# A change to a kernel

A Trainium2 kernel in raw Bass. Each change is traced through the code before it is run; then its result is given, and at the end why.

## The inputs

From the reference program:

~~~python
kernel_name = 'mk_flamingo_gated_d2_seqx_r8_d88a8e'
~~~

The reference program's inputs, by name, type and shape:

~~~text
x: float32 [4, 256, 256]
ctx_1024: float32 [4, 256, 128]
mask_BxS2_bf1: bool [4, 256]
g_xattn: float32 [2]
g_ffn: float32 [2]
L0_xattn_in_proj_w: float32 [256, 128]
L0_xattn_conv_w: float32 [256, 1, 4]
L0_xattn_conv_b: float32 [256]
L0_xattn_x_proj_w: float32 [40, 256]
L0_xattn_dt_proj_w: float32 [256, 8]
L0_xattn_dt_proj_b: float32 [256]
L0_xattn_A_log: float32 [256, 16]
L0_xattn_D: float32 [256]
L0_ffn_c_fc: float32 [256, 1024]
L0_ffn_c_proj: float32 [256, 1024]
L1_xattn_Wq: float32 [256, 2048]
L1_xattn_Wk: float32 [128, 1024]
L1_xattn_Wv: float32 [128, 1024]
L1_xattn_Wo: float32 [2048, 256]
L1_ffn_gate_w: float32 [64, 256]
L1_ffn_w_gate: float32 [64, 256, 128]
L1_ffn_w_up: float32 [64, 256, 128]
L1_ffn_w_down: float32 [64, 128, 256]
~~~

## The kernel

This version passes the check below. Parts that the changes do not touch are left out, as marked.

~~~python
from contextlib import ExitStack
import concourse.bass as bass
from concourse import mybir
F32 = mybir.dt.float32
BF16 = mybir.dt.bfloat16
U32 = mybir.dt.uint32
U8 = mybir.dt.uint8
ALU = mybir.AluOpType
ACT = mybir.ActivationFunctionType
AX = mybir.AxisListType
P = 128
NB, L, DM = 4, 256, 256
NT = NB * L // P
T = NB * L
DC = 128
ND = 2
NST, NTAP, RANK = 16, 4, 8
NPROJ = RANK + 2 * NST
HID = 1024
NH, NKV, HD = 16, 8, 128
NE, TOPK, CAP, FE = 64, 8, 128, 128
REC = DM + 2 * TOPK + 1
EPS = 1e-5
# ... lines 24 to 27 left out
WCOLS = NSLOT * SLOTW
KVCOL = WCOLS - 2 * NKV * T
def wait(eng, sem, value):
# ... lines 31 to 37 stand in the diff
            for lag, fn in stages:
                t = s - lag
                if 0 <= t < count:
                    fn(t, t % unroll, t // unroll, t)
# ... lines 42 to 48 stand in the diff
                for base in range(head, end, 1)[:unroll]:
                    for lag, fn in stages:
                        r = (base - lag) % unroll
                        fn(i * unroll + (base - lag), r, i + (base - lag - r) // unroll, base - lag)
        at = end
    straight(range(count, count + depth))
def flamingo_kernel(
    nc, x, ctx_tokens, mask, g_xattn, g_ffn, in_proj_w, conv_w, conv_b, x_proj_w, dt_proj_w, dt_proj_b,
    A_log, D_skip, c_fc, c_proj, Wq, Wk, Wv, Wo, gate_w, w_gate, w_up, w_down, out,
):
    stack = ExitStack()
    with stack:
        sem = lambda name: stack.enter_context(nc.semaphore(name))
        sbuf = lambda name, shape, dt=F32: stack.enter_context(nc.sbuf_tensor(name, shape, dt))
        NREC = NE * CAP
        xg_dram = nc.dram_tensor("dispatched", [NREC + T * TOPK, REC], F32, kind="Internal").ap()
        yk_dram = nc.dram_tensor("expert_out", [T * TOPK + NREC, DM], F32, kind="Internal").ap()
        ident = sbuf("ident", [P, P])
        identb = sbuf("identb", [P, P], BF16)
        tri = sbuf("tri", [P, P])
        ones = sbuf("ones", [P, P])
        iota_e = sbuf("iota_e", [P, NE])
# ... lines 71 to 76 stand in the diff
        xres = sbuf("xres", [P, NT, DM])
        gateT = sbuf("gateT", [P, ND, NE])
        weights = sbuf("weights", [P, WCOLS])
        kT = weights[:, KVCOL:KVCOL + NKV * T].rearrange("p (j t) -> p j t", j=NKV)
        vS = weights[:, KVCOL + NKV * T:WCOLS].rearrange("p (s c) -> p s c", s=NT)
        NTMP = 23000
        NTAIL = 2700
        tmp = sbuf("tmp", [P, NTMP])
        def carver(area, size):
            at = [0]
# ... lines 87 to 94 left out
        v2 = lambda ap, a: ap.rearrange("p (a b) -> p a b", a=a)
# ... lines 96 to 156 left out
        stf, mvf, rsf, sml, wsc = ft(16), ft(8), ft(4), ft(16), ft(16)
        tail = carver(tmp[:, NTMP - NTAIL:NTMP], NTAIL)
        xT = v2(tail(ND * T), ND)
# ... lines 160 to 192 stand in the diff
        hh = v2(ra(2 * FE), 2)
        hT = v2(ra(2 * CAP), 2)
        ysb = v2(ra(8 * DM), 8)
        wsl = v2(ra(8), 8)
        msc = v2(ra(8 * 2), 8)
        junk = v2(ra(2 * 16), 2)
        row = v2(ra(8, U32), 8)
        yall = v2(weights[:, 0:4 * TOPK * DM], 4)
        ysum = v2(ra(2 * DM), 2)
        initrec = sbuf("initrec", [P, REC])
        zeros = sbuf("zeros", [P, 1024])
        ps = stack.enter_context(nc.psum_tensor("ps", [P, 8 * 512], F32))
        bank = lambda k, n=1: ps[:, 512 * k:512 * (k + n)]
# ... lines 206 to 212 stand in the diff
        ctxT_ps, smallT_ps, ctxT_sb, smallT_sb = sem("ctxT_ps"), sem("smallT_ps"), sem("ctxT_sb"), sem("smallT_sb")
        xin_ps, upad_sb, conv_done, u_sb = sem("xin_ps"), sem("upad_sb"), sem("conv_done"), sem("u_sb")
        xdbl_ps, xdbl_sb, split_done, stacked = sem("xdbl_ps"), sem("xdbl_sb"), sem("split_done"), sem("stacked")
# ... lines 216 to 223 left out
        dve_chain, pool_chain = sem("dve_chain"), sem("pool_chain")
# ... lines 225 to 234 left out
        mask_done = sem("mask_done")
        q_ps, q_sb, vb_done = sem("q_ps"), sem("q_sb"), sem("vb_done")
        s_ps, smax_done, nm_done, exp_done, rc_done = (sem("s_ps"), sem("smax_done"), sem("nm_done"),
                                                       sem("exp_done"), sem("rc_done"))
# ... lines 239 to 249 stand in the diff
        xgT_ps, xgT_sb, gu_ps, sil_done, h_done = (sem("xgT_ps"), sem("xgT_sb"), sem("gu_ps"), sem("sil_done"),
                                                   sem("h_done"))
        hT_ps, hT_sb, yd_ps, ysb_done = sem("hT_ps"), sem("hT_sb"), sem("yd_ps"), sem("ysb_done")
        msc1, msc2, msc3, row_done = sem("msc1"), sem("msc2"), sem("msc3"), sem("row_done")
        scatter_go = sem("scatter_go")
# ... lines 255 to 261 stand in the diff
            sp.dma_start(in_n, in_proj_w.rearrange("(e p) c -> p e c", p=P)).then_inc(ld_ctx, 16)
            sp.dma_start(xres[:, :, :], x.rearrange("b (h p) d -> p (b h) d", p=P)).then_inc(ld_x, 16)
            sp.dma_start(xp_n[0:NPROJ, :], x_proj_w).then_inc(ld_small, 16)
            sp.dma_start(dtp_n, dt_proj_w.rearrange("(e p) r -> p e r", p=P)).then_inc(ld_small, 16)
            sp.dma_start(gate_n[0:NE, :], gate_w).then_inc(ld_small, 16)
# ... lines 267 to 271 left out
            sp.wait_ge(consts, NCONST)
            sp.wait_ge(pool_chain, 6)
            sp.dma_start(xg_dram[0:NREC, :].rearrange("(e c) f -> c e f", c=CAP),
                         initrec[:, :].unsqueeze(1).to_broadcast([P, NE, REC])).then_inc(init_done, 16)
            ykz = yk_dram[0:T * TOPK, :].rearrange("(p i r) d -> p i (r d)", p=P, r=4)
            sp.dma_start(ykz, zeros[:, :].unsqueeze(1).to_broadcast([P, T * TOPK // P // 4, 4 * DM])
                         ).then_inc(init_done, 16)
            sp.wait_ge(kv_sb, 32)
            sp.wait_ge(conv_done, 2)
            for w, src in enumerate((c_fc, c_proj)):
                sp.dma_start(v2(wraw[:, w], ND), src.rearrange("(c p) h -> p c h", p=P)).then_inc(ld_mlp, 16)
            def load_experts(e, slot, signal):
                dst = weights[:, bass.ds(slot * SLOTW, 2 * SLOTW)]
                gu = dst[:, 0:4 * DM].rearrange("p (w g f) -> p w g f", g=2, f=FE)
                for g, w in enumerate((w_gate, w_up)):
                    sp.dma_start(gu[:, :, g, :], w[bass.ds(e, 2)].rearrange("a (c p) f -> p (a c) f", p=P)
# ... lines 288 to 318 stand in the diff
            sp.wait_ge(init_done, 32)
            sp.wait_ge(dispatched, 16 * NT * TOPK)
            def load_xg(t, r, q, low):
# ... lines 322 to 326 left out
                src = xg_dram[bass.ds(t * CAP, 2 * CAP), :].rearrange("(a p) f -> p a f", p=P)
                sp.dma_start(xg[:, r:r + 2, :], src).then_inc(xg_ld[r // 2], 16)
# ... lines 329 to 351 left out
        def _(pool):
# ... lines 353 to 375 left out
            pool.memset(sel.bitcast(F32), 0.0).then_inc(pool_chain, 1)
            for n in range(3):
                pool.wait_ge(pool_chain, 2 + n)
                pool.affine_select(out=selv, in_=selv, compare_op=ALU.not_equal, fill=1.0,
                                   base=-(RANK + n * NPROJ), pattern=[[-1, 2 * NST], [0, P]],
                                   channel_multiplier=1).then_inc(pool_chain, 1)
            pool.wait_ge(pool_chain, 5)
            pool.wait_ge(u_sb, 2)
            for e in range(ND):
                pool.memset(dA[:, e].rearrange("p (b l) -> p b l", b=NB)[:, :, 0:1], 0.0).then_inc(sel_done, 1)
            pool.memset(ones[:, :], 1.0).then_inc(consts, 1)
            pool.memset(tri[:, :], 1.0).then_inc(consts, 1)
            pool.wait_ge(consts, 8)
            pool.affine_select(out=tri[:, :], in_=tri[:, :], compare_op=ALU.is_gt, fill=0.0, base=0,
                               pattern=[[1, P]], channel_multiplier=-1).then_inc(consts, 1)
            io = dict(allow_small_or_imprecise_dtypes=True)
# ... lines 392 to 397 stand in the diff
            pool.memset(initrec[:, DM + TOPK:REC - 1], 0.0).then_inc(consts, 1)
            pool.memset(initrec[:, REC - 1:REC], -1.0).then_inc(consts, 1)
            pool.memset(zeros[:, :], 0.0).then_inc(pool_chain, 1)
            pool.wait_ge(pool_chain, 6)
            def prods(t, r, q, low):
                for e in range(ND):
# ... lines 404 to 407 left out
                    wait(pool, prod_used, m - 1 if low > 0 or e > 0 else 0)
                    pool.tensor_tensor(prod[:, e], hst[:, e], csb[:, r], ALU.mult).then_inc(prod_done, 1)
            run_steps(pool, NST, 2, [(0, prods)])
            def rstd(src, dst, stats, tmp_count, signal, t):
                pool.wait_ge(stats, t + 1)
                pool.tensor_scalar(dst, src, EPS, None, ALU.add).then_inc(pool_chain, 1)
                tmp_count[0] += 1
                pool.wait_ge(pool_chain, tmp_count[0])
                pool.tensor_tensor(dst, dst, nhalf[:, 0:1], ALU.pow).then_inc(signal, 1)
            chain = [6]
            for s in range(NT + 6):
                if s < NT:
# ... lines 420 to 422 left out
                    rstd(mvf[:, 2 * r + 1:2 * r + 2], rsf[:, r:r + 1], st_done, chain, rstd_done, s)
                if 0 <= s - 2 < NT:
                    t, r = s - 2, (s - 2) % 2
                    pool.wait_ge(relu_done, t + 1)
                    wait(pool, qf_done, t - 1)
                    pool.tensor_tensor(sq[:, r], rl[:, r], rl[:, r], ALU.mult).then_inc(sq_done, 1)
                if 0 <= s - 5 < NT:
                    t, r = s - 5, (s - 5) % 2
# ... lines 431 to 475 stand in the diff
                pool.wait_ge(ysb_done, t + 1)
                pool.sem_inc(scatter_go, 1)
                pool.indirect_dma_start(yk_dram, bass.IndirectOffsetOnAxis(row[:, r], 0), ysb[:, r, :],
                                        None).then_inc(scattered[r % 4], 16)
            run_steps(pool, NE, 8, [(0, scatter)])
        @block.scalar
        def _(act):
# ... lines 483 to 486 left out
            act.activation(aexp, alog, ACT.Exp).then_inc(a_exp, 1)
            for n in range(2):
                act.wait_ge(ctxT_ps, n + 1)
                act.activation(ctxT[:, 512 * n:512 * n + 512], bank(n), ACT.Copy).then_inc(ctxT_sb, 1)
            act.wait_ge(consts, 5)
# ... lines 492 to 501 left out
            for t in range(NT):
                act.activation(zs[:, t], xres[:, t, :], ACT.Silu, bias=nb1[:, t:t + 1],
                               scale=rs1[:, t:t + 1]).then_inc(zs_done, 1)
# ... lines 505 to 530 left out
            def da(t, r, q, low):
                for e in range(ND):
# ... lines 533 to 537 left out
                    act.activation(bl(dA[:, e]), bl(dt[:, e]), ACT.Exp,
                                   scale=aneg[:, e, bass.ds(t, 1)]).then_inc(da_rdy, 1)
# ... lines 540 to 549 left out
            for s in range(NT + 7):
# ... lines 551 to 564 left out
                if 0 <= t < NT:
                    r = t % 2
                    act.wait_ge(r1_done, t + 1)
                    act.activation(xmid[:, r].rearrange("p c t -> p (c t)"), xr1[:, r], ACT.Copy).then_inc(mid_done, 1)
                t = s - 4
                if 0 <= t < NT:
                    r = t % 2
                    act.wait_ge(qT_ps, t + 1)
                    wait(act, o_ps, t - 1)
                    act.activation(qT[:, r].rearrange("p h t -> p (h t)"), bank(6).bitcast(BF16), ACT.Copy).then_inc(qT_sb, 1)
                t = s - 3
                if 0 <= t < NT:
# ... lines 577 to 579 left out
                    wait(act, qb_done, t - 1)
                    act.activation(qf[:, r], sq[:, r], ACT.Identity, bias=wsc[:, 8:9],
                                   scale=sml[:, 8 * r + 3:8 * r + 4]).then_inc(qf_done, 1)
                t = s - 6
# ... lines 584 to 596 stand in the diff
                    act.wait_ge(pn_done, t - 1)
# ... lines 598 to 631 stand in the diff
                    act.wait_ge(gu_ps, t - 1)
                act.activation(xgT[:, r % 2].rearrange("p c t -> p (c t)"), bank(r % 2)[:, 0:DM], ACT.Copy
# ... lines 634 to 639 left out
            def hT_evac(t, r, q, low):
# ... lines 641 to 643 left out
                act.activation(hT[:, r % 2], bank(4 + r % 2)[:, 0:CAP], ACT.Copy).then_inc(hT_sb, 1)
# ... lines 645 to 647 left out
        def _(pe):
            mm = lambda o, a, b, s, e, **k: pe.matmul(o, a, b, start=s, stop=e, **k)
# ... lines 650 to 753 left out
            for s in range(NT + 7):
# ... lines 755 to 776 left out
                if 0 <= t < NT:
                    r = t % 2
                    pe.wait_ge(qb_done, t + 1)
                    wait(pe, qT_sb, t)
# ... lines 781 to 785 left out
                    wait(pe, x2_done, t)
                    for h in range(HID // P):
                        ins = mm(bank(7)[:, 0:DM], qT[:, r, h], w2T[:, h], h == 0, h == HID // P - 1)
                    ins.then_inc(o_ps, 1)
                t = s - 6
                if 0 <= t < NT:
                    r = t % 2
                    pe.wait_ge(xn3_done, t + 1)
                    wait(pe, xT3_sb, t)
# ... lines 795 to 819 stand in the diff
                for a in range(2):
                    for c in range(2):
# ... lines 822 to 879 stand in the diff
                    pe.wait_ge(xgT_sb, t - 1)
                for c in range(ND):
                    ins = pe.transpose(bank(r % 2)[:, c * P:(c + 1) * P], xg[:, r, c * P:(c + 1) * P], ident[:, :])
# ... lines 883 to 885 left out
            def gate_up(t, r, q, low):
# ... lines 887 to 891 left out
                at = pair_at(t, r, low) + r % 2 * 2 * DM
# ... lines 893 to 912 left out
        def _(dve):
            chain = [0]
            def link(ins):
                chain[0] += 1
                ins.then_inc(dve_chain, 1)
                dve.wait_ge(dve_chain, chain[0])
# ... lines 919 to 940 left out
            for e in range(ND):
# ... lines 942 to 944 left out
                for j in range(NTAP - 1):
                    ins = dve.scalar_tensor_tensor(out=cav(e), in0=tap(e, j), scalar=cw[:, e, j:j + 1], in1=cav(e),
# ... lines 947 to 995 left out
            for b in range(NB):
                dve.wait_ge(yT_ps, b + 1)
                xv = xres[:, 2 * b:2 * b + 2, :].rearrange("p a d -> p (a d)")
# ... lines 999 to 1014 left out
            for s in range(NT + 7):
# ... lines 1016 to 1062 left out
                if 0 <= t < NT:
                    r = t % 2
                    dve.wait_ge(o_ps, t + 1)
                    dve.scalar_tensor_tensor(out=xres[:, t, :], in0=bank(7)[:, 0:DM], scalar=sml[:, 8 * r + 4:8 * r + 5],
                                             in1=xres[:, t, :], op0=ALU.mult, op1=ALU.add).then_inc(x2_done, 1)
                t = s - 5
                if 0 <= t < NT:
                    r = t % 2
                    dve.wait_ge(x2_done, t + 1)
                    link(dve.bn_stats(st3[:, 8 * r:8 * r + 6], xres[:, t, :]))
                    dve.bn_aggr(mv3[:, 2 * r:2 * r + 2], st3[:, 8 * r:8 * r + 6]).then_inc(st3_done, 1)
                    dve.wait_ge(rstd3_done, t + 1)
                    wait(dve, xT3_ps, t - 1)
                    dve.tensor_scalar(xn3[:, r], xres[:, t, :], mv3[:, 2 * r:2 * r + 1], rs3[:, r:r + 1],
                                      ALU.subtract, ALU.mult).then_inc(xn3_done, 1)
            dve.wait_ge(ld_mask, 16)
# ... lines 1079 to 1169 stand in the diff
                me = iota_e[:, bass.ds(t, 1)]
                dve.wait_ge(xg_ld[r // 2], 16 * (q + 1))
                if low >= 8:
# ... lines 1173 to 1176 left out
                dve.scalar_tensor_tensor(out=junk[:, ru, 0:8], in0=top_i, scalar=me, in1=top_w, op0=ALU.is_equal,
                                         op1=ALU.mult, accum_out=wsl[:, r]).then_inc(msc1, 1)
                dve.scalar_tensor_tensor(out=junk[:, ru, 8:16], in0=top_i, scalar=me, in1=rank1[:, :],
                                         op0=ALU.is_equal, op1=ALU.mult, accum_out=msc[:, r, 0:1]).then_inc(msc1, 1)
# ... lines 1181 to 1224 left out
~~~

## The check

Each version is built for the chip and then run in the instruction-level simulator with its race detector on. The run must end, and the outputs must be finite and agree with the reference within bounds. A version can fail by a data race, a semaphore race, a deadlock, NaN or inf, wrong values, a read of memory that it has not written, or a refusal by the build. The simulator fills memory that was never written with NaN and refuses most reads of bytes that still belong to an earlier tile.

## Change 1, to the kernel above

~~~diff
--- before.py
+++ after.py
@@ -31,7 +31,7 @@
     if isinstance(value, int) and value <= 0:
         return
     eng.wait_ge(sem, value)
-def run_steps(eng, count, unroll, stages, cuts=()):
+def run_steps(eng, count, unroll, stages, cuts=(), first=None):
     depth = max(lag for lag, _ in stages)
     def straight(steps):
         for s in steps:
@@ -42,7 +42,7 @@
     up = lambda n: -(-n // unroll) * unroll
     at = 0
     for end in (*cuts, count):
-        head = min(at + up(depth + (unroll if at == 0 else 0)), end)
+        head = min(first if first is not None else at + up(depth + (unroll if at == 0 else 0)), end)
         straight(range(at, head))
         if head < end:
             with eng.Fori(0, (end - head) // unroll) as i:
@@ -71,6 +71,7 @@
         rank1 = sbuf("rank1", [P, TOPK])
         drop_row = sbuf("drop_row", [P, NT * TOPK])
         empty_row = sbuf("empty_row", [P, NE])
+        tok8 = sbuf("tok8", [P, NT])
         nhalf = sbuf("nhalf", [P, 8])
         gates = sbuf("gates", [P, 4])
         tg = sbuf("tg", [P, 4])
@@ -160,33 +161,36 @@
         xn3 = v2(tail(2 * DM), 2)
         st3, mv3, rs3 = tail(16), tail(8), tail(4)
         ab = carver(tmp, NTMP - NTAIL)
-        vbuf = ab(NB * 2 * HD).rearrange("p (b s d) -> p b s d", b=NB, s=2)
+        vbuf = ab(2 * 2 * HD).rearrange("p (m s d) -> p m s d", m=2, s=2)
         Pn = ab(2 * 512).rearrange("p (r a s) -> p r a s", r=2, a=2)
-        qTh = v2(ab(2 * T), 2)
+        qTh = ab(2 * 2 * L).rearrange("p (m u t) -> p m u t", m=2, u=2)
         sm = ab(2 * 512).rearrange("p (r a s) -> p r a s", r=2, a=2)
         pe_ = ab(2 * 512).rearrange("p (r a s) -> p r a s", r=2, a=2)
         pT = ab(2 * 512).rearrange("p (r a s) -> p r a s", r=2, a=2)
-        attT = ab(4 * L).rearrange("p (b u t) -> p b u t", b=2, u=2)
-        wq_sb = ab(2 * ND * HD).rearrange("p (u c d) -> p u c d", u=2, c=ND)
-        wo_sb = v2(ab(2 * DM), 2)
+        attT = ab(4 * L).rearrange("p (m u t) -> p m u t", m=2, u=2)
+        wq_sb = ab(2 * ND * 2 * HD).rearrange("p (m c d) -> p m c d", m=2, c=ND)
+        wo_sb = v2(ab(NH * DM), NH)
         mx, nm, sume, rc = v2(ab(4), 2), v2(ab(4), 2), v2(ab(4), 2), v2(ab(4), 2)
         mask_sb = ab(NB * L, U8)
         maskb = v2(ab(NB * L), NB)
+        mask_now = ab(L)
         valid = ab(NB)
+        rec = v2(ab(2 * REC), 2)
+        xTr = v2(ab(DM), ND)
+        rp = v2(ab(2 * NE), 2)
+        oh = v2(ab(2 * TOPK * NE), 2)
+        ohp = ab(TOPK * NE)
+        fl = v2(ab(2 * NE), 2)
+        cum = ab(NE)
+        idxu = v2(ab(2 * TOPK, U32), 2)
+        posk = ab(TOPK)
+        locf = ab(TOPK)
+        loc2 = ab(TOPK)
+        loc = v2(ab(2 * TOPK, U32), 2)
+        rst = v2(ab(2 * 6), 2)
+        rmv = v2(ab(2 * 4), 2)
+        rsm = v2(ab(2 * 4), 2)
         ra = carver(tmp, NTMP)
-        rec = v2(ra(NT * REC), NT)
-        xTr = ra(2 * DM).rearrange("p (r c t) -> p r c t", r=2, c=ND)
-        rp = v2(ra(2 * NE), 2)
-        oh = v2(ra(2 * TOPK * NE), 2)
-        ohp = ra(TOPK * NE)
-        fl = v2(ra(2 * NE), 2)
-        cum = v2(ra(NT * NE), NT)
-        idxu = v2(ra(2 * TOPK, U32), 2)
-        posk = ra(TOPK)
-        locf = ra(TOPK)
-        loc2 = ra(TOPK)
-        loc = v2(ra(NT * TOPK, U32), NT)
-        rsm = ra(32)
         xg = v2(ra(8 * REC), 8)
         xgT = ra(2 * DM).rearrange("p (r c t) -> p r c t", r=2, c=ND)
         sil = v2(ra(2 * FE), 2)
@@ -206,7 +210,7 @@
         ld_ctx, ld_small, ld_x, ld_kv = sem("ld_ctx"), sem("ld_small"), sem("ld_x"), sem("ld_kv")
         ld_vec = sem("ld_vec")
         ld_gates, ld_mask, ld_mlp = sem("ld_gates"), sem("ld_mask"), sem("ld_mlp")
-        ld_wq, ld_wo, ld_preA, ld_preB = sem("ld_wq"), sem("ld_wo"), sem("ld_preA"), sem("ld_preB")
+        ld_wo, ld_preA, ld_preB = sem("ld_wo"), sem("ld_preA"), sem("ld_preB")
         init_done = sem("init_done")
         consts, sel_done = sem("consts"), sem("sel_done")
         tanh_done = sem("tanh_done")
@@ -239,11 +243,14 @@
         pn_done, pT_ps, pT_sb, pv_ps, att_sb, ao_ps, x3_done = (sem("pn_done"), sem("pT_ps"), sem("pT_sb"),
                                                                 sem("pv_ps"), sem("att_sb"), sem("ao_ps"), sem("x3_done"))
         rc_raw, smax_go = sem("rc_raw"), sem("smax_go")
+        ld_wq = [sem("ld_wq0"), sem("ld_wq1")]
         st4_done, rstd4_done, rec_done = sem("st4_done"), sem("rstd4_done"), sem("rec_done")
         rT_ps, rT_sb, lg_ps, rmax_done, rexp_done = (sem("rT_ps"), sem("rT_sb"), sem("lg_ps"),
                                                      sem("rmax_done"), sem("rexp_done"))
         fl_done, pos_ps, pos_used, loc_done, dispatched = (sem("fl_done"), sem("pos_ps"), sem("pos_used"),
                                                            sem("loc_done"), sem("dispatched"))
+        route_chain, route_go, rstd4_sum, cum_done, rec_free = (sem("route_chain"), sem("route_go"), sem("rstd4_sum"),
+                                                                sem("cum_done"), sem("rec_free"))
         xg_ld = [sem(f"xg_ld{r}") for r in range(4)]
         w_ld = [sem(f"w_ld{r}") for r in range(4)]
         scattered = [sem(f"scattered{r}") for r in range(4)]
@@ -255,7 +262,11 @@
         yk_ld = [sem(f"yk_ld{r}") for r in range(4)]
         ysum_done, out_done, stored = sem("ysum_done"), sem("out_done"), sem("stored")
         block = stack.enter_context(nc.Block())
-        NCONST = 17
+        NCONST = 18
+        NU = 2 * NKV
+        run_units = lambda eng, stages: run_steps(eng, NB * NU, NU, stages, first=NU)
+        def tile_at(step, h, fn):
+            return step - h, lambda t, r, q, low: fn(h, q, 2 * q + h) if r == h else None
         @block.sync
         def _(sp):
             sp.dma_start(ctxn, ctx_tokens.rearrange("b (h p) c -> p (b h) c", p=P)).then_inc(ld_ctx, 16)
@@ -288,31 +299,21 @@
                                  ).then_inc(signal, 16)
                 sp.dma_start(v2(dst[:, 4 * DM:], 2), w_down[bass.ds(e, 2)].rearrange("a p f -> p a f")
                              ).then_inc(signal, 16)
-            def load_wq(j):
-                wqv = Wq.rearrange("(c p) (h d) -> p h c d", p=P, d=HD)
-                for n in range(2):
-                    src = (wqv[:, 2 * j + n] if isinstance(j, int)
-                           else wqv[:, bass.ds(2 * j + n, 1)].rearrange("p a c d -> p (a c) d"))
-                    sp.dma_start(wq_sb[:, n], src).then_inc(ld_wq, 16)
-            def load_wo(j):
-                src = Wo[bass.ds(j * 2 * HD, 2 * HD), :].rearrange("(u d) n -> d u n", d=HD)
-                sp.dma_start(wo_sb, src).then_inc(ld_wo, 16)
+            wq_cols = Wq.rearrange("(c p) n -> p c n", p=P)
+            def load_wq(t, r, q, low):
+                if r % 2:
+                    return
+                j = r // 2
+                if low >= 4:
+                    sp.wait_ge(q_ps, NKV * q + j - 1)
+                sp.dma_start(wq_sb[:, j % 2], wq_cols[:, :, 2 * j * HD:(2 * j + 2) * HD]).then_inc(ld_wq[j % 2], 16)
             sp.wait_ge(x1_done, NB)
             for e in range(0, PRE, 2):
                 load_experts(e, e, ld_preA)
             sp.wait_ge(x2_done, NT)
-            load_wq(0)
-            load_wo(0)
             sp.dma_start(mask_sb, mask.rearrange("b s -> (b s)").partition_broadcast(P)).then_inc(ld_mask, 16)
-            def next_wq(t, r, j, low):
-                if r == 2:
-                    sp.wait_ge(q_ps, 4 * j + 4)
-                    load_wq(j + 1)
-            def next_wo(t, r, j, low):
-                if r == 7:
-                    sp.wait_ge(ao_ps, 4 * j + 4)
-                    load_wo(j + 1)
-            run_steps(sp, 8 * (NKV - 1), 8, [(0, next_wq), (2, next_wo)])
+            sp.dma_start(wo_sb, Wo.rearrange("(h d) n -> d h n", d=HD)).then_inc(ld_wo, 16)
+            run_units(sp, [(0, load_wq)])
             sp.wait_ge(x3_done, NB * NKV)
             for e in range(PRE, NSLOT, 2):
                 load_experts(e, e, ld_preB)
@@ -392,6 +393,7 @@
             pool.iota(iota_e[:, :], [[1, NE]], base=0, channel_multiplier=0, **io).then_inc(consts, 1)
             pool.iota(rank1[:, :], [[1, TOPK]], base=1, channel_multiplier=0, **io).then_inc(consts, 1)
             pool.iota(drop_row[:, :], [[P, NT * TOPK]], base=NREC, channel_multiplier=1, **io).then_inc(consts, 1)
+            pool.iota(tok8[:, :], [[P * TOPK, NT]], base=-1, channel_multiplier=TOPK, **io).then_inc(consts, 1)
             pool.iota(empty_row[:, :], [[CAP, NE]], base=T * TOPK + 1, channel_multiplier=1, **io).then_inc(consts, 1)
             pool.memset(initrec[:, 0:DM], 0.0).then_inc(consts, 1)
             pool.memset(initrec[:, DM:DM + TOPK], -1.0).then_inc(consts, 1)
@@ -431,45 +433,37 @@
                     if t >= 2:
                         pool.wait_ge(xn3_done, t - 1)
                     rstd(mv3[:, 2 * r + 1:2 * r + 2], rs3[:, r:r + 1], st3_done, chain, rstd3_done, t)
-            def vcopy(j, b):
-                src = (vS[:, 2 * b:2 * b + 2, bass.ds(j * HD, HD)])
-                pool.tensor_copy(vbuf[:, b], src).then_inc(vb_done, 1)
+            def vcopy(t, r, q, low):
+                if r % 2:
+                    return
+                j = r // 2
+                if low >= 4:
+                    pool.wait_ge(pv_ps, t - 2)
+                pool.tensor_copy(vbuf[:, j % 2], vS[:, bass.ds(2 * q, 2), j * HD:(j + 1) * HD]).then_inc(vb_done, 1)
+            def rstd4(h, q, k):
+                pool.wait_ge(st4_done, k + 1)
+                pool.tensor_scalar(rmv[:, h, 2:3], rmv[:, h, 1:2], EPS, None, ALU.add).then_inc(rstd4_sum, 1)
+                pool.wait_ge(rstd4_sum, k + 1)
+                pool.tensor_tensor(rmv[:, h, 2:3], rmv[:, h, 2:3], nhalf[:, 0:1], ALU.pow).then_inc(rstd4_done, 1)
+            def dispatch(ranks):
+                def fn(h, q, k):
+                    pool.wait_ge(loc_done, k + 1)
+                    pool.sem_inc(scatter_go, 1)
+                    for i in ranks:
+                        pool.indirect_dma_start(xg_dram, bass.IndirectOffsetOnAxis(loc[:, h, i:i + 1], 0), rec[:, h, :],
+                                                None).then_inc(dispatched, 16)
+                    if h == 1 and ranks[-1] == TOPK - 1:
+                        pool.wait_ge(dispatched, 16 * 2 * TOPK * (q + 1))
+                        pool.sem_inc(rec_free, 1)
+                return fn
+            third = (range(0, 3), range(3, 6), range(6, TOPK))
             pool.wait_ge(kv_sb, 32)
             pool.wait_ge(x2_done, NT)
-            for b in range(NB):
-                vcopy(0, b)
-            def norm(t, r, j, low):
-                r2 = r % 2
-                pool.wait_ge(rc_done, t + 1)
-                if low >= 2:
-                    pool.wait_ge(pT_ps, t - 1)
-                pool.tensor_tensor(Pn[:, r2], pe_[:, r2], rc[:, r2].unsqueeze(2).to_broadcast([P, 2, L]),
-                                   ALU.mult).then_inc(pn_done, 1)
-            def next_v(t, r, j, low):
-                if r % 2 == 1 and low < 8 * (NKV - 1):
-                    pool.wait_ge(pv_ps, t + 1)
-                    vcopy(j + 1, r // 2)
-            run_steps(pool, 8 * NKV, 8, [(0, norm), (3, next_v)], cuts=(8 * (NKV - 1),))
-            def dispatch(t):
-                pool.wait_ge(loc_done, t + 1)
-                for k in range(TOPK):
-                    pool.indirect_dma_start(xg_dram, bass.IndirectOffsetOnAxis(loc[:, t, k:k + 1], 0), rec[:, t, :],
-                                            None).then_inc(dispatched, 16)
-            for s in range(NT):
-                r = s % 2
-                if s == 0:
-                    pool.wait_ge(x3_done, NB * NKV)
-                    pool.iota(rec[:, :, REC - 1], [[P * TOPK, NT]], base=-1, channel_multiplier=TOPK,
-                              **io).then_inc(pool_chain, 1)
-                    chain[0] += 1
-                if s >= 2:
-                    pool.wait_ge(rec_done, s - 1)
-                rstd(rsm[:, 4 * r + 1:4 * r + 2], rsm[:, 4 * r + 2:4 * r + 3], st4_done, chain, rstd4_done, s)
-                if s == 0:
-                    pool.wait_ge(init_done, 32)
-                if s >= 1:
-                    dispatch(s - 1)
-            dispatch(NT - 1)
+            pool.wait_ge(init_done, 32)
+            pool.sem_inc(rec_free, 1)
+            run_units(pool, [(1, vcopy), tile_at(20, 0, rstd4), tile_at(21, 1, rstd4),
+                             *(tile_at(26 + i, 0, dispatch(third[i])) for i in range(3)),
+                             *(tile_at(29 + i, 1, dispatch(third[i])) for i in range(3))])
             def scatter(t, r, q, low):
                 if low >= 4:
                     pool.wait_ge(scattered[r % 4], 16 * (2 * q + r // 4))
@@ -584,13 +578,15 @@
                 if 0 <= t < NT:
                     act.wait_ge(xT3_ps, t + 1)
                     act.activation(xT[:, :, t * P:(t + 1) * P], v2(bank(1)[:, 0:DM], ND), ACT.Copy).then_inc(xT3_sb, 1)
-            def q_evac(n, j, low):
-                h, uu = n // 2, n % 2
-                act.wait_ge(q_ps, 4 * j + n + 1)
-                if low > 0:
-                    act.wait_ge(s_ps, 8 * j - 8 + 4 * h + 4)
-                act.activation(qTh[:, uu, 512 * h:512 * h + 512], bank(6), ACT.Copy).then_inc(q_sb, 1)
-            def exps(t, r, j, low):
+            def q_evac(t, r, q, low):
+                if r % 2:
+                    return
+                j = r // 2
+                act.wait_ge(q_ps, NKV * q + j + 1)
+                if low >= 4:
+                    act.wait_ge(s_ps, t - 2)
+                act.activation(qTh[:, j % 2].rearrange("p u t -> p (u t)"), bank(6), ACT.Copy).then_inc(q_sb, 1)
+            def exps(t, r, q, low):
                 r2 = r % 2
                 act.wait_ge(nm_done, t + 1)
                 if low >= 2:
@@ -598,34 +594,32 @@
                 for a in range(2):
                     act.activation(pe_[:, r2, a], sm[:, r2, a], ACT.Exp, bias=nm[:, r2, a:a + 1], scale=HD ** -0.5,
                                    accum_out=sume[:, r2, a:a + 1]).then_inc(exp_done, 1)
-            def qs(t, r, j, low):
-                if r in (0, 2):
-                    q_evac(2 + r // 2, j, low - r)
-                elif r in (4, 6) and low < 8 * (NKV - 1):
-                    q_evac(r // 2 - 2, j + 1, 8)
-            def pv_evac(t, r, j, low):
-                b, uu = r // 2, r % 2
+            def norm(t, r, q, low):
+                r2 = r % 2
+                act.wait_ge(rc_done, t + 1)
+                if low >= 2:
+                    act.wait_ge(pT_ps, t - 1)
+                for a in range(2):
+                    ins = act.activation(Pn[:, r2, a], pe_[:, r2, a], ACT.Copy, scale=rc[:, r2, a:a + 1])
+                ins.then_inc(pn_done, 1)
+            def pv_evac(t, r, q, low):
+                j, uu = r // 2, r % 2
                 act.wait_ge(pv_ps, t + 1)
                 if low >= 4:
-                    act.wait_ge(ao_ps, t // 2 - 1 if isinstance(t, int) else 4 * j + b - 1)
-                act.activation(attT[:, b % 2, uu], bank(4 + r % 2)[:, 0:L], ACT.Copy).then_inc(att_sb, 1)
+                    act.wait_ge(ao_ps, NKV * q + j - 1)
+                act.activation(attT[:, j % 2, uu], bank(4)[:, uu * L:(uu + 1) * L], ACT.Copy).then_inc(att_sb, 1)
+            def rT_evac(h, q, k):
+                act.wait_ge(rT_ps, k + 1)
+                if h == 1:
+                    act.wait_ge(lg_ps, k)
+                act.activation(xTr.rearrange("p c t -> p (c t)"), bank(5)[:, 0:DM], ACT.Copy).then_inc(rT_sb, 1)
+            def rexp(h, q, k):
+                act.wait_ge(rmax_done, k + 1)
+                act.activation(rp[:, h], bank(5)[:, DM:DM + NE], ACT.Exp, bias=rsm[:, h, 0:1],
+                               accum_out=rsm[:, h, 1:2]).then_inc(rexp_done, 1)
             act.preload_act_table(ACT.Exp)
-            q_evac(0, 0, 0)
-            q_evac(1, 0, 0)
-            run_steps(act, 8 * NKV, 8, [(0, exps), (0, qs), (1, pv_evac)], cuts=(8 * (NKV - 1),))
-            for s in range(NT + 1):
-                t = s
-                if t < NT:
-                    r = t % 2
-                    act.wait_ge(rT_ps, t + 1)
-                    wait(act, lg_ps, t - 1)
-                    act.activation(xTr[:, r].rearrange("p c t -> p (c t)"), bank(r)[:, 0:DM], ACT.Copy).then_inc(rT_sb, 1)
-                t = s
-                if t < NT:
-                    r = t % 2
-                    act.wait_ge(rmax_done, t + 1)
-                    act.activation(rp[:, r], bank(2 + r)[:, 0:NE], ACT.Exp, bias=rsm[:, 8 + 4 * r:9 + 4 * r],
-                                   accum_out=rsm[:, 9 + 4 * r:10 + 4 * r]).then_inc(rexp_done, 1)
+            run_units(act, [(2, exps), (0, q_evac), (3, pv_evac), (2, norm), tile_at(22, 0, rT_evac),
+                            tile_at(23, 0, rexp), tile_at(24, 1, rT_evac), tile_at(26, 1, rexp)])
             def xgT_evac(t, r, q, low):
                 act.wait_ge(xgT_ps, t + 1)
                 if low >= 2:
@@ -795,25 +789,28 @@
                     for c in range(ND):
                         ins = pe.transpose(bank(1)[:, c * P:(c + 1) * P], xn3[:, r, c * P:(c + 1) * P], ident[:, :])
                     ins.then_inc(xT3_ps, 1)
-            def q_proj(n, j, low):
-                h, uu = n // 2, n % 2
-                pe.wait_ge(ld_wq, 32 * (j + 1))
-                if low > 0 or n > 0:
-                    pe.wait_ge(q_sb, 4 * j + n)
-                for c in range(ND):
-                    ins = mm(bank(6), wq_sb[:, uu, c], xT[:, c, 512 * h:512 * h + 512], c == 0, c == 1)
+            def q_proj(t, r, q, low):
+                if r % 2:
+                    return
+                j = r // 2
+                pe.wait_ge(ld_wq[j % 2], 16 * (NKV // 2 * q + j // 2 + 1))
+                if low >= 2:
+                    pe.wait_ge(q_sb, NKV * q + j)
+                for uu in range(2):
+                    for c in range(ND):
+                        ins = mm(bank(6)[:, uu * L:(uu + 1) * L], wq_sb[:, j % 2, c, uu * HD:(uu + 1) * HD],
+                                 xT[:, c, bass.ds(q * L, L)], c == 0, c == 1)
                 ins.then_inc(q_ps, 1)
-            def scores(t, r, j, low):
-                b, uu = r // 2, r % 2
-                pe.wait_ge(q_sb, 4 * j + 2 * (b // 2) + uu + 1)
+            def scores(t, r, q, low):
+                j, uu = r // 2, r % 2
+                pe.wait_ge(q_sb, NKV * q + j + 1)
                 if low >= 2:
                     pe.wait_ge(smax_done, 2 * t - 2)
                 for a in range(2):
-                    ins = mm(bank(r % 2)[:, a * L:(a + 1) * L], qTh[:, uu, b * L + a * P:b * L + (a + 1) * P],
-                             kT[:, j, b * L:(b + 1) * L] if isinstance(j, int)
-                             else kT[:, bass.ds(j, 1), b * L:(b + 1) * L].rearrange("p a s -> p (a s)"), True, True)
+                    ins = mm(bank(r % 2)[:, a * L:(a + 1) * L], qTh[:, j % 2, uu, a * P:(a + 1) * P],
+                             kT[:, j, bass.ds(q * L, L)], True, True)
                 ins.then_inc(s_ps, 1)
-            def p_turn(t, r, j, low):
+            def p_turn(t, r, q, low):
                 pe.wait_ge(pn_done, t + 1)
                 if low >= 2:
                     pe.wait_ge(pT_sb, t - 1)
@@ -822,58 +819,51 @@
                         ins = pe.transpose(bank(2 + r % 2)[:, c * L + a * P:c * L + (a + 1) * P],
                                            Pn[:, r % 2, a, c * P:(c + 1) * P], ident[:, :])
                 ins.then_inc(pT_ps, 1)
-            def q_groups(t, r, j, low):
-                if r in (0, 2):
-                    q_proj(2 + r // 2, j, 1)
-                elif r in (4, 6) and low < 8 * (NKV - 1):
-                    q_proj(r // 2 - 2, j + 1, 1)
-            def pv(t, r, j, low):
-                b = r // 2
+            def pv(t, r, q, low):
+                j, uu = r // 2, r % 2
                 pe.wait_ge(pT_sb, t + 1)
-                pe.wait_ge(vb_done, 4 * j + b + 1)
-                if low >= 2:
-                    pe.wait_ge(att_sb, t - 1)
+                pe.wait_ge(vb_done, NKV * q + j + 1)
+                if low >= 1:
+                    pe.wait_ge(att_sb, t)
                 for c in range(2):
-                    ins = mm(bank(4 + r % 2)[:, 0:L], vbuf[:, b, c], pT[:, r % 2, c], c == 0, c == 1)
+                    ins = mm(bank(4)[:, uu * L:(uu + 1) * L], vbuf[:, j % 2, c], pT[:, r % 2, c], c == 0, c == 1)
                 ins.then_inc(pv_ps, 1)
-            def att_out(t, r, j, low):
+            def att_out(t, r, q, low):
                 if r % 2 == 0:
                     return
-                b = r // 2
-                pe.wait_ge(ld_wo, 16 * (j + 1))
+                j = r // 2
                 pe.wait_ge(att_sb, t + 1)
-                if low > 1:
-                    pe.wait_ge(x3_done, 4 * j + b)
+                if low >= 2:
+                    pe.wait_ge(x3_done, NKV * q + j)
                 for a in range(2):
                     for uu in range(2):
-                        ins = mm(bank(7)[:, a * DM:(a + 1) * DM], attT[:, b % 2, uu, a * P:(a + 1) * P], wo_sb[:, uu],
-                                 uu == 0, uu == 1)
+                        ins = mm(bank(7)[:, a * DM:(a + 1) * DM], attT[:, j % 2, uu, a * P:(a + 1) * P],
+                                 wo_sb[:, 2 * j + uu], uu == 0, uu == 1)
                 ins.then_inc(ao_ps, 1)
+            def r_turn(h, q, k):
+                pe.wait_ge(rec_done, k + 1)
+                if h == 1:
+                    pe.wait_ge(rexp_done, k)
+                for c in range(ND):
+                    ins = pe.transpose(bank(5)[:, c * P:(c + 1) * P], rec[:, h, c * P:(c + 1) * P], ident[:, :])
+                ins.then_inc(rT_ps, 1)
+            def logits(h, q, k):
+                pe.wait_ge(rT_sb, k + 1)
+                if h == 1:
+                    pe.wait_ge(pos_used, k)
+                for c in range(ND):
+                    ins = mm(bank(5)[:, DM:DM + NE], xTr[:, c], gateT[:, c], c == 0, c == 1)
+                ins.then_inc(lg_ps, 1)
+            def positions(h, q, k):
+                pe.wait_ge(fl_done, k + 1)
+                pe.wait_ge(cum_done, k + 1)
+                mm(bank(5)[:, DM + NE:DM + 2 * NE], tri[:, :], fl[:, h], True, False)
+                mm(bank(5)[:, DM + NE:DM + 2 * NE], ones[:, :], cum, False, True).then_inc(pos_ps, 1)
             pe.wait_ge(xT3_sb, NT)
-            q_proj(0, 0, 0)
-            q_proj(1, 0, 1)
-            run_steps(pe, 8 * NKV, 8, [(0, scores), (1, p_turn), (0, q_groups), (2, att_out), (1, pv)],
-                      cuts=(8 * (NKV - 1),))
-            for t in range(NT + 1):
-                if t < NT:
-                    r = t % 2
-                    pe.wait_ge(rec_done, t + 1)
-                    wait(pe, rT_sb, t - 1)
-                    for c in range(ND):
-                        ins = pe.transpose(bank(r)[:, c * P:(c + 1) * P], rec[:, t, c * P:(c + 1) * P], ident[:, :])
-                    ins.then_inc(rT_ps, 1)
-                    pe.wait_ge(rT_sb, t + 1)
-                    wait(pe, rexp_done, t - 1)
-                    for c in range(ND):
-                        ins = mm(bank(2 + r)[:, 0:NE], xTr[:, r, c], gateT[:, c], c == 0, c == 1)
-                    ins.then_inc(lg_ps, 1)
-                if t >= 1:
-                    k = t - 1
-                    r = k % 2
-                    pe.wait_ge(fl_done, k + 1)
-                    wait(pe, pos_used, k - 1)
-                    mm(bank(4 + r)[:, 0:NE], tri[:, :], fl[:, r], True, False)
-                    mm(bank(4 + r)[:, 0:NE], ones[:, :], cum[:, k], False, True).then_inc(pos_ps, 1)
+            pe.wait_ge(ld_wo, 16)
+            run_units(pe, [(2, scores), (3, p_turn), (0, q_proj), (4, att_out),
+                           tile_at(22, 0, r_turn), tile_at(23, 0, logits), tile_at(24, 1, r_turn),
+                           tile_at(25, 0, positions), tile_at(26, 1, logits), tile_at(28, 1, positions), (3, pv)])
             def xg_turn(t, r, q, low):
                 pe.wait_ge(xg_ld[r // 2], 16 * (q + 1))
                 if low >= 2:
@@ -1079,91 +1069,105 @@
             link(dve.tensor_scalar(maskb.rearrange("p b s -> p (b s)"), mask_sb, -1.0, 1e30, ALU.add, ALU.mult))
             link(dve.tensor_reduce(valid, maskb, AX.X, ALU.max))
             link(dve.tensor_scalar(valid, valid, -1.0, None, ALU.is_gt))
-            def smax(t, r, j, low):
-                b, r2 = r // 2, r % 2
+            dve.memset(cum, 0.0).then_inc(cum_done, 1)
+            dve.wait_ge(consts, NCONST)
+            def smax(t, r, q, low):
+                r2 = r % 2
+                if r == 0:
+                    if low >= 2:
+                        dve.wait_ge(smax_done, 2 * t)
+                    dve.tensor_copy(mask_now, maskb[:, bass.ds(q, 1)].rearrange("p a s -> p (a s)")).then_inc(mask_done, 1)
+                    dve.wait_ge(mask_done, q + 1)
                 dve.wait_ge(s_ps, t + 1)
                 if low >= 2:
                     dve.wait_ge(exp_done, 2 * t - 2)
                 dve.sem_inc(smax_go, 1)
                 for a in range(2):
-                    dve.tensor_tensor_reduce(sm[:, r2, a], bank(r2)[:, a * L:(a + 1) * L], maskb[:, b], 1.0, -3e38,
+                    dve.tensor_tensor_reduce(sm[:, r2, a], bank(r2)[:, a * L:(a + 1) * L], mask_now, 1.0, -3e38,
                                              ALU.add, ALU.max, mx[:, r2, a:a + 1]).then_inc(smax_done, 1)
                 dve.wait_ge(smax_done, 2 * t + 2)
                 dve.tensor_scalar(nm[:, r2], mx[:, r2], -(HD ** -0.5), None, ALU.mult).then_inc(nm_done, 1)
-            def pT_evac(t, r, j, low):
+            def pT_evac(t, r, q, low):
                 dve.wait_ge(pT_ps, t + 1)
                 if low >= 2:
                     dve.wait_ge(pv_ps, t - 1)
                 dve.tensor_copy(pT[:, r % 2].rearrange("p a s -> p (a s)"), bank(2 + r % 2)).then_inc(pT_sb, 1)
-            def recips(t, r, j, low):
-                b, r2 = r // 2, r % 2
+            def recips(t, r, q, low):
+                r2 = r % 2
                 dve.wait_ge(exp_done, 2 * t + 2)
                 if low >= 2:
                     dve.wait_ge(pn_done, t - 1)
                 dve.reciprocal(rc[:, r2], sume[:, r2]).then_inc(rc_raw, 1)
                 dve.wait_ge(rc_raw, t + 1)
-                dve.tensor_scalar(rc[:, r2], rc[:, r2], valid[:, b:b + 1], None, ALU.mult).then_inc(rc_done, 1)
-            def x3(t, r, j, low):
+                dve.tensor_scalar(rc[:, r2], rc[:, r2], valid[:, bass.ds(q, 1)], None, ALU.mult).then_inc(rc_done, 1)
+            def x3(t, r, q, low):
                 if r % 2 == 0:
                     return
-                b = r // 2
-                dve.wait_ge(ao_ps, 4 * j + b + 1)
-                if low >= 8:
-                    dve.wait_ge(x3_done, 4 * j + b - 3)
-                xv = xres[:, 2 * b:2 * b + 2, :].rearrange("p a d -> p (a d)")
+                j = r // 2
+                dve.wait_ge(ao_ps, NKV * q + j + 1)
+                if low >= 2:
+                    dve.wait_ge(x3_done, NKV * q + j)
+                xv = xres[:, bass.ds(2 * q, 2), :].rearrange("p a d -> p (a d)")
                 dve.scalar_tensor_tensor(out=xv, in0=bank(7), scalar=tg[:, 1:2], in1=xv, op0=ALU.mult,
                                          op1=ALU.add).then_inc(x3_done, 1)
-            run_steps(dve, 8 * NKV, 8, [(0, smax), (1, pT_evac), (0, recips), (2, x3)], cuts=(8 * (NKV - 1),))
-            dve.wait_ge(x3_done, NB * NKV)
-            link(dve.memset(cum[:, 0], 0.0))
-            dve.wait_ge(consts, NCONST)
-            for s in range(NT + 1):
-                t = s
-                if t < NT:
-                    r = t % 2
-                    v = lambda k: rsm[:, 4 * r + k:4 * r + k + 1]
-                    st = locf[:, 0:6]
-                    link(dve.bn_stats(rsm[:, 16 + 8 * r:22 + 8 * r], xres[:, t, :]))
-                    dve.bn_aggr(rsm[:, 4 * r:4 * r + 2], rsm[:, 16 + 8 * r:22 + 8 * r]).then_inc(st4_done, 1)
-                    dve.wait_ge(rstd4_done, t + 1)
-                    dve.tensor_scalar(rec[:, t, 0:DM], xres[:, t, :], v(0), v(2), ALU.subtract, ALU.mult
-                                      ).then_inc(rec_done, 1)
-                if t >= 1:
-                    k, rk = t - 1, (t - 1) % 2
-                    dve.wait_ge(pos_ps, k + 1)
-                    dve.tensor_tensor(v2(ohp, TOPK), v2(oh[:, rk], TOPK),
-                                      bank(4 + rk)[:, 0:NE].unsqueeze(1).to_broadcast([P, TOPK, NE]), ALU.mult
-                                      ).then_inc(pos_used, 1)
-                    dve.wait_ge(pos_used, k + 1)
-                    drop = drop_row[:, k * TOPK:(k + 1) * TOPK]
-                    link(dve.tensor_reduce(posk, v2(ohp, TOPK), AX.X, ALU.add))
-                    link(dve.scalar_tensor_tensor(out=locf, in0=rec[:, k, DM:DM + TOPK], scalar=float(CAP), in1=posk,
+            LINKS = 24
+            links = [0]
+            def rlink(q, ins):
+                links[0] += 1
+                ins.then_inc(route_chain, 1)
+                dve.wait_ge(route_chain, LINKS * q + links[0])
+            xk = lambda k: xres[:, bass.ds(k, 1), :].rearrange("p a d -> p (a d)")
+            def stats4(h, q, k):
+                if h == 0:
+                    links[0] = 0
+                dve.wait_ge(rec_free, q + 1)
+                dve.wait_ge(x3_done, NKV * (q + 1))
+                rlink(q, dve.bn_stats(rst[:, h], xk(k)))
+                dve.bn_aggr(rmv[:, h, 0:2], rst[:, h]).then_inc(st4_done, 1)
+            def norm4(h, q, k):
+                dve.wait_ge(rstd4_done, k + 1)
+                dve.tensor_copy(rec[:, h, REC - 1:REC], tok8[:, bass.ds(k, 1)])
+                dve.tensor_scalar(rec[:, h, 0:DM], xk(k), rmv[:, h, 0:1], rmv[:, h, 2:3], ALU.subtract, ALU.mult
+                                  ).then_inc(rec_done, 1)
+            def rmax(h, q, k):
+                dve.wait_ge(lg_ps, k + 1)
+                dve.tensor_reduce(rsm[:, h, 0:1], bank(5)[:, DM:DM + NE], AX.X, ALU.max, negate=True
+                                  ).then_inc(rmax_done, 1)
+            def choose(h, q, k):
+                top_i, top_w = rec[:, h, DM:DM + TOPK], rec[:, h, DM + TOPK:DM + 2 * TOPK]
+                dve.wait_ge(rexp_done, k + 1)
+                rlink(q, dve.reciprocal(rsm[:, h, 2:3], rsm[:, h, 1:2]))
+                rlink(q, dve.tensor_scalar(rp[:, h], rp[:, h], rsm[:, h, 2:3], None, ALU.mult))
+                dve.sem_inc(route_go, 1)
+                rlink(q, dve.max(top_w, rp[:, h]))
+                dve.sem_inc(route_go, 1)
+                rlink(q, dve.max_index(idxu[:, h], top_w, rp[:, h]))
+                rlink(q, dve.tensor_copy(top_i, idxu[:, h]))
+                rlink(q, dve.tensor_tensor(v2(oh[:, h], TOPK), iota_e[:, :].unsqueeze(1).to_broadcast([P, TOPK, NE]),
+                                           top_i.unsqueeze(2).to_broadcast([P, TOPK, NE]), ALU.is_equal))
+                dve.tensor_reduce(fl[:, h], oh[:, h].rearrange("p (k e) -> p e k", k=TOPK), AX.X, ALU.add
+                                  ).then_inc(fl_done, 1)
+            def slots(h, q, k):
+                drop = drop_row[:, bass.ds(k * TOPK, TOPK)]
+                dve.wait_ge(pos_ps, k + 1)
+                dve.tensor_tensor(v2(ohp, TOPK), v2(oh[:, h], TOPK),
+                                  bank(5)[:, DM + NE:DM + 2 * NE].unsqueeze(1).to_broadcast([P, TOPK, NE]), ALU.mult
+                                  ).then_inc(pos_used, 1)
+                dve.wait_ge(fl_done, k + 1)
+                dve.tensor_tensor(cum, cum, fl[:, h], ALU.add).then_inc(cum_done, 1)
+                dve.wait_ge(pos_used, k + 1)
+                rlink(q, dve.tensor_reduce(posk, v2(ohp, TOPK), AX.X, ALU.add))
+                rlink(q, dve.scalar_tensor_tensor(out=locf, in0=rec[:, h, DM:DM + TOPK], scalar=float(CAP), in1=posk,
                                                   op0=ALU.mult, op1=ALU.add))
-                    link(dve.tensor_tensor(loc2, locf, drop, ALU.subtract))
-                    link(dve.scalar_tensor_tensor(out=locf, in0=posk, scalar=float(CAP), in1=loc2, op0=ALU.is_lt,
+                rlink(q, dve.tensor_tensor(loc2, locf, drop, ALU.subtract))
+                rlink(q, dve.scalar_tensor_tensor(out=locf, in0=posk, scalar=float(CAP), in1=loc2, op0=ALU.is_lt,
                                                   op1=ALU.mult))
-                    dve.tensor_tensor(loc[:, k], locf, drop, ALU.add).then_inc(loc_done, 1)
-                if t < NT:
-                    r = t % 2
-                    w = lambda k: rsm[:, 8 + 4 * r + k:9 + 4 * r + k]
-                    dve.wait_ge(lg_ps, t + 1)
-                    dve.tensor_reduce(w(0), bank(2 + r)[:, 0:NE], AX.X, ALU.max, negate=True).then_inc(rmax_done, 1)
-                    dve.wait_ge(rexp_done, t + 1)
-                    link(dve.reciprocal(w(2), w(1)))
-                    link(dve.tensor_scalar(rp[:, r], rp[:, r], w(2), None, ALU.mult))
-                    top_w = rec[:, t, DM + TOPK:DM + 2 * TOPK]
-                    top_i = rec[:, t, DM:DM + TOPK]
-                    link(dve.max(top_w, rp[:, r]))
-                    link(dve.max_index(idxu[:, r], top_w, rp[:, r]))
-                    link(dve.tensor_copy(top_i, idxu[:, r]))
-                    ohv = v2(oh[:, r], TOPK)
-                    link(dve.tensor_tensor(ohv, iota_e[:, :].unsqueeze(1).to_broadcast([P, TOPK, NE]),
-                                           top_i.unsqueeze(2).to_broadcast([P, TOPK, NE]), ALU.is_equal))
-                    dve.tensor_reduce(fl[:, r], oh[:, r].rearrange("p (k e) -> p e k", k=TOPK), AX.X, ALU.add
-                                      ).then_inc(fl_done, 1)
-                    dve.wait_ge(fl_done, t + 1)
-                    if t + 1 < NT:
-                        link(dve.tensor_tensor(cum[:, t + 1], cum[:, t], fl[:, r], ALU.add))
+                rlink(q, dve.tensor_tensor(loc[:, h], locf, drop, ALU.add))
+                dve.sem_inc(loc_done, 1)
+            run_units(dve, [(2, smax), (3, pT_evac), (2, recips),
+                            tile_at(20, 0, stats4), tile_at(21, 0, norm4), tile_at(21, 1, stats4),
+                            tile_at(22, 1, norm4), tile_at(23, 0, rmax), tile_at(24, 0, choose), tile_at(25, 0, slots),
+                            tile_at(26, 1, rmax), tile_at(27, 1, choose), tile_at(28, 1, slots), (4, x3)])
             def rows(t, r, q, low):
                 ru = r % 2
                 top_i, top_w = xg[:, r, DM:DM + TOPK], xg[:, r, DM + TOPK:DM + 2 * TOPK]
~~~

### Trace

1. Diff in order.
   - `run_steps` gains `first`.
   - New SBUF `tok8`. `ab` is recarved: vbuf, qTh and wq_sb become two slots, wo_sb holds all 16 heads, `mask_now` is new, and the routing buffers move in from `ra`.
   - Semaphores: `ld_wq` pair, `route_chain`, `route_go`, `rstd4_sum`, `cum_done`, `rec_free`. NCONST becomes 18.
   - SP loads Wq per head pair and Wo once.
   - Pool: `tok8` iota, vcopy, rstd4 and dispatch in thirds; norm moves to ACT.
   - ACT, PE and DVE: attention runs batch-outer, with routing of the previous batch interleaved. Routing shares bank 5 (columns 0:256 transpose, 256:320 logits, 320:384 positions); pv uses bank 4 halves.

2. Loop shape. Count is 64, unroll 16, head 16; the loop has i=0..2 and bases 16..31. Can lag 30 give a negative unit at i=0? At base 16, low is -14 and r is 2, but `if r == h else None` skips it. `tile_at(31,1)` has lag 30 and fires at base 31 with low 1, q=i. All tile steps lie in 20..31, so each fires once per trip. In the tail, lag 20 reaches t=48 at s=68, q=3. Tiles q=0..3 each run once.

3. Counts. Per q, `rlink` runs 1+6+5=12 times per half, 24 in all, matching `LINKS = 24`; the reset sits in `stats4` h=0 at step 20, before every other link. New const: one iota, so 17 becomes 18. `dispatched` reaches 16*2*8=256 per batch and 1024 at the end, which equals 16*NT*TOPK.

4. Space in `ab`, in words. vbuf 512 and seven buffers of 1024 give 7680; wo_sb 4096 makes 11776; the small ones, masks and valid reach about 13332; routing adds about 2742. The total is near 16074 of 20300. Expert buffers in `ra` alias the low part, but `load_xg` follows `sp.wait_ge(dispatched, 16 * NT * TOPK)`, which follows the last routing and hence the last x3.

5. Weight loads. Does load j overwrite a slot in use? Slot j%2 was last read by j-2, and `sp.wait_ge(q_ps, NKV * q + j - 1)` covers it. The PE wait 16*(4q + j//2 + 1) is on that slot's own semaphore, so two DMAs in flight never share a count. Wo is one DMA, awaited by `pe.wait_ge(ld_wo, 16)`.

6. Attention buffers.
   - qTh: `act.wait_ge(s_ps, t - 2)` covers units through 2j-3, the last of pair j-2.
   - vbuf: `pv_ps, t - 2` is the same bound.
   - attT: `ao_ps >= 8q+j-1` covers pair j-2.
   - Pn: norm waits `pT_ps, t - 1`. pe_ from exps is read by norm after `rc_done`, which follows `exp_done`.
   - mask_now: rewritten at r=0 after `smax_done >= 2t`, read after `mask_done >= q+1`. The printed lines show no other increment of `mask_done`.
   - Bank 4: pv(t) waits `att_sb >= t`, so ACT has left the whole bank, not just the half.

7. Deadlock? In step s PE runs scores(s-2), then p_turn(s-3), which needs norm from ACT step s-1, then q_proj, att_out(s-4), which needs pv_evac from step s-1, then tiles, then pv(s-3). pv needs pT_evac in DVE step s, which needs only p_turn. x3 at DVE step 19 finishes batch 0 before stats4 at 20. Tiles: stats 20, rstd Pool 20, norm4 21, r_turn 22, rT_evac 22, logits/rmax/rexp 23, choose 24, positions and slots 25. Each waits on the same or an earlier step. stats4 of q=1 (step 36) needs `rec_free` 2, given at Pool step 31. No cycle shows.

8. Routing SBUF. cum: slots adds after `pos_ps`, so PE has read it; the next positions waits `cum_done`, and the next add is ordered through `pos_ps`. rec and loc: reused only after `rec_free`, which follows DMA completion. xTr: h=1 waits `lg_ps >= k`; for h=0 the next batch's r_turn waits `rec_done`, issued by DVE after an rmax that had waited on the last logits. The same chain covers tok8's copy into rec, followed by DVE instructions in strict FIFO. norm's `Copy` with a per-partition SBUF scale is an ordinary ACTIVATE operand.

9. Bank 5. The Trainium skill's PSUM page says that two engines on one bank and quadrant collide even at disjoint columns, and that reads count too. All these accesses cover 128 partitions, so every pair needs an order.
   - logits h0 after rT_evac h0: `rT_sb >= k+1`.
   - r_turn h1 after rexp h0: `pe.wait_ge(rexp_done, k)`, which also implies rmax h0.
   - logits h1 after slots h0: `pe.wait_ge(pos_used, k)`.
   - positions h1 after rexp h1: `fl_done` follows choose h1, which waited `rexp_done`.
   - next r_turn h0 after slots h1: `rec_done` comes later on DVE.

10. Which line holds positions h0 (PE step 25) behind rT_evac h1 (ACT step 24, reading `bank(5)[:, 0:DM]`)? Take q=0. PE issues r_turn h1 at step 24; its rT_ps=2 releases ACT's read. PE at step 25 then does scores(23), p_turn(22), att_out(21) and positions h0, which writes columns 320:384. positions waits `fl_done >= 1` and `cum_done >= 1`. `fl_done` 1 comes from choose h0, which needs `rexp_done >= 1` from ACT step 23, before rT_evac h1.

11. Could another wait of PE or DVE cover it? ACT step 24 runs exps(22), q_evac for unit 24, pv_evac(21), norm(22), and only then rT_evac h1. PE's p_turn(22) needs norm(22) and att_out(21) needs pv_evac(21), both ahead of the evacuation on that queue. DVE step 24 needs exps(22), also ahead. The first wait on `rT_sb` 2 is logits h1 at PE step 26, after positions. So nothing orders the PE write of bank 5 against the ACT read of bank 5. slots h0 on DVE, which waits `pos_ps`, likewise reads bank 5, and in the last batch, where no recips runs ahead of it in the step, that read too is unordered with that ACT read.

12. Does timing hide it? choose h0 is several chained DVE instructions, while the evacuation is one short ACTIVATE, so overlap in time is unlikely. A detector working on ordering would still report it; one working on byte overlap would not, since 0:256 and 320:384 are disjoint. The guards in step 9 at disjoint columns (`pos_used`, `rexp_done`) fit bank-level rules.

13. Remaining: values. Wo rows 2j+uu match heads, tok8 has the old formula, and GQA pairs 2j, 2j+1 share kT j. Nothing differs. Waits on `scatter_go`, if any, are in lines left out.

14. Weighing. Semaphore counts, slots and loop bounds close. The one open place is bank 5: positions h0 against rT_evac h1, repeated in every batch, unordered on any schedule though rarely simultaneous. The forecast is a PSUM bank conflict reported as a data race, with a pass as the main alternative if only bytes or actual overlap are checked.

Verdict before the run: it fails with a data race (chance of passing: 42 in 100).

### Result

The version failed with a data race.

~~~text
PsumBankConflict: PSUM bank conflict (core 0): PE WRITE(ps) and the earlier Activation READ(ps) both use PSUM bank 5, partitions 0-31, and nothing orders them: the earlier instruction is Activation instruction #290 and engine PE is only synchronized with Activation instructions through #289.
Prior Instruction I-1800 : ACT Activation wait:S[lg_ps]>=R[Activation_tmp_1759] out=[dt.float32@tmp_set+13878:[[23000, 128], [1, 256]]] in=[dt.float32@ps_set+2560:[[4096, 128], [1, 256]], 0, 1, 0] func=ActivationFunctionType.Copy  update:S[rT_sb]++1
Current Instruction I-3455 :  PE Matmult wait:S[cum_done]>=R[PE_tmp_3346] out=[dt.float32@ps_set+2880:[[4096, 128], [1, 64]]] in=[dt.float32@tmp_set+15798:[[23000, 128], [1, 64]], dt.float32@tri_set:[[128, 128], [1, 128]]] start_tensor_calc=True stop_tensor_calc=False tile_size=(128, 128) tile_position=(0, 0) 
~~~

## Trying a fix

Steps 10 and 11 found this. The prior read at 2560 is rT_evac h1 (bank 5, columns 0:256, instruction #290); the PE write at 2880 is positions h0 (from column 320). PE knows Activation only through #289. positions h0 needs that evacuation's rT_sb count, k+2.

~~~diff
--- before.py
+++ after.py
@@ -858,4 +858,6 @@
                 pe.wait_ge(fl_done, k + 1)
                 pe.wait_ge(cum_done, k + 1)
+                if h == 0:
+                    pe.wait_ge(rT_sb, k + 2)
                 mm(bank(5)[:, DM + NE:DM + 2 * NE], tri[:, :], fl[:, h], True, False)
                 mm(bank(5)[:, DM + NE:DM + 2 * NE], ones[:, :], cum, False, True).then_inc(pos_ps, 1)
~~~

For h = 0, k is 2q, and rT_sb reaches 2q+2 exactly when rT_evac h1 ends. Its inputs, r_turn h1 and the ACT work ahead of it, need only PE steps up to 24, so the wait at step 25 closes no cycle. slots h0 is then ordered through pos_ps. Every other bank 5 pair has a wait. No space or total changes; the main risk is a later fault that the simulator had not yet reached. Chance of passing: 82 in 100.

The patched version passed the check.

The pass confirms the bank 5 pair as the fault and shows no second one behind it; the patched version was not run on a chip. The wait cures the fault: `positions` h=0 now follows `rT_evac` h=1. It gives up the overlap of that evacuation with `positions` h=0 and with some of the PE work between it and `logits` h=1, where PE waited for the evacuation anyway. The same wait in `choose` h=0, ahead of `fl_done`, would also order the pair, but would hold back DVE.

## Why change 1 failed

The deciding rule, in both the message and the Trainium skill's PSUM page, is bank × 32-partition quadrant, even at disjoint columns. Before the change, transposes used `bank(r)`, logits `bank(2 + r)` and positions `bank(4 + r)`, so this pair never shared a bank. A chip raises `PSUM_COLLISION` if the two overlap in time, and nothing in the failing version prevents that; it was not run there.

The trace in hindsight. The forecast was right, and by the right cause. Steps 9 to 11 decided it and hold: step 9 set bank-level ordering as the test, step 10 picked the pair, and step 11 showed that PE's first wait for the evacuation comes too late.

The result settles the doubt in step 12: the checker objects at bank level without byte overlap, and unlikely overlap in time does not excuse the pair. Step 11's second pair, the `slots` h=0 read, is not named by the message; the patched version orders it through `pos_ps`, behind the added wait. Step 6's `mask_done` and step 13's `scatter_go` rested partly on left-out lines. Step 7 said that `pT_evac` needs only `p_turn`, but it also waits `dve.wait_ge(pv_ps, t - 1)`; that `pv` belongs to an earlier step, so the absence of a cycle stands.

To carry over. When several small PSUM results are packed into one bank and the halves of a pipeline interleave, check each access by PE, ScalarE or VectorE, reads included, against the other two engines' accesses in the same bank and 32-partition quadrant, whatever the columns, and name the wait that orders each pair.
